# A change to a kernel

A Trainium2 kernel in raw Bass. Each change is traced through the code before it is run; then its result is given, and at the end why.

## The inputs

From the reference program:

~~~python
kernel_name = 'mk_decoder_postln_d4_seqx_r8_cb5e9e'
~~~

The reference program's inputs, by name, type and shape:

~~~text
x: float32 [32, 128, 128]
ctx_768: float32 [32, 77, 96]
mask_BxS_bf1: bool [32, 128]
mask_BxS2_bf1: bool [32, 77]
L0_attn_W_Q: float32 [32, 128, 32]
L0_attn_W_K: float32 [32, 128, 32]
L0_attn_W_V: float32 [256, 128, 1]
L0_attn_W_O: float32 [256, 1, 128]
L0_attn_b_Q: float32 [32, 32]
L0_attn_b_K: float32 [32, 32]
L0_attn_b_V: float32 [256, 1]
L0_attn_virtual_k: float32 [16, 32, 32]
L0_attn_virtual_v: float32 [16, 256, 1]
L0_xattn_Wq: float32 [128, 512]
L0_xattn_Wk: float32 [96, 512]
L0_xattn_Wv: float32 [96, 512]
L0_xattn_Wo: float32 [512, 128]
L0_xattn_bo: float32 [128]
L0_ffn_norm_scale: float32 [128]
L0_ffn_gate_w: float32 [128, 8]
L0_ffn_gate_b: float32 [8]
L0_ffn_mlp1_w: float32 [8, 128, 512]
L0_ffn_mlp1_b: float32 [8, 512]
L0_ffn_mlp2_w: float32 [8, 256, 128]
L0_ffn_mlp2_b: float32 [8, 128]
L1_attn_Wq: float32 [128, 128]
L1_attn_bq: float32 [128]
L1_attn_Wk: float32 [128, 128]
L1_attn_bk: float32 [128]
L1_attn_Wv: float32 [128, 128]
L1_attn_bv: float32 [128]
L1_attn_Wo: float32 [128, 128]
L1_attn_bo: float32 [128]
L1_xattn_w_q: float32 [128, 128]
L1_xattn_b_q: float32 [128]
L1_xattn_w_k: float32 [96, 128]
L1_xattn_b_k: float32 [128]
L1_xattn_w_v: float32 [96, 128]
L1_xattn_b_v: float32 [128]
L1_xattn_w_o: float32 [128, 128]
L1_xattn_b_o: float32 [128]
L1_ffn_router_w: float32 [128, 8]
L1_ffn_w1: float32 [8, 128, 128]
L1_ffn_w2: float32 [8, 128, 128]
L1_ffn_shared_gate_up: float32 [128, 256]
L1_ffn_shared_down: float32 [128, 128]
L1_ffn_shared_gate_w: float32 [128, 1]
L2_attn_Wq: float32 [128, 1024]
L2_attn_Wk: float32 [128, 1024]
L2_attn_Wv: float32 [128, 1024]
L2_attn_Wg: float32 [128, 1024]
L2_attn_bg: float32 [1024]
L2_attn_Wo: float32 [1024, 128]
L2_attn_ln1_w: float32 [128]
L2_attn_ln1_b: float32 [128]
L2_attn_ln2_w: float32 [128]
L2_attn_ln2_b: float32 [128]
L2_attn_W1: float32 [128, 512]
L2_attn_b1: float32 [512]
L2_attn_W2: float32 [512, 128]
L2_attn_b2: float32 [128]
L2_xattn_Wq: float32 [128, 128]
L2_xattn_Wk: float32 [96, 128]
L2_xattn_Wv: float32 [96, 128]
L2_xattn_W_film_in: float32 [128, 256]
L2_xattn_b_film_in: float32 [256]
L2_xattn_W_film_out: float32 [128, 256]
L2_xattn_b_film_out: float32 [256]
L2_xattn_g_norm_in: float32 [128]
L2_xattn_b_norm_in: float32 [128]
L2_xattn_g_norm_out: float32 [128]
L2_xattn_b_norm_out: float32 [128]
L2_xattn_g_ffn: float32 [128]
L2_xattn_b_ffn: float32 [128]
L2_xattn_W1: float32 [128, 512]
L2_xattn_b1: float32 [512]
L2_xattn_W2: float32 [512, 128]
L2_xattn_b2: float32 [128]
L2_xattn_log_dt: float32 [128]
L2_xattn_A_re: float32 [128, 64]
L2_xattn_A_im: float32 [128, 64]
L2_xattn_C_re: float32 [128, 64]
L2_xattn_C_im: float32 [128, 64]
L2_xattn_D_skip: float32 [128]
L2_xattn_mod_gate: float32 []
L2_ffn_Wg: float32 [128, 8]
L2_ffn_W1: float32 [8, 128, 512]
L2_ffn_b1: float32 [8, 512]
L2_ffn_W2: float32 [8, 512, 128]
L2_ffn_b2: float32 [8, 128]
L3_attn_Wq: float32 [128, 128]
L3_attn_bq: float32 [128]
L3_attn_Wk: float32 [128, 128]
L3_attn_bk: float32 [128]
L3_attn_Wv: float32 [128, 128]
L3_attn_bv: float32 [128]
L3_xattn_Wq: float32 [128, 128]
L3_xattn_bq: float32 [128]
L3_xattn_Wk: float32 [128, 96]
L3_xattn_bk: float32 [128]
L3_xattn_Wv: float32 [128, 96]
L3_xattn_bv: float32 [128]
L3_xattn_Wo: float32 [128, 128]
L3_xattn_bo: float32 [128]
L3_ffn_scale: float32 [128]
L3_ffn_centroids: float32 [8, 128]
L3_ffn_up_w: float32 [8, 128, 512]
L3_ffn_down_w: float32 [8, 256, 128]
~~~

## The kernel

This version passes the check below. Parts that the changes do not touch are left out, as marked.

~~~python
import math
from collections import namedtuple
from contextlib import ExitStack, contextmanager
import concourse.bass as bass
from concourse import mybir
ACT = mybir.ActivationFunctionType
ALU = mybir.AluOpType
AXX = mybir.AxisListType.X
F32 = mybir.dt.float32
U8 = mybir.dt.uint8
BF16 = mybir.dt.bfloat16
B_ALL = 32
P = 128
NB = 8
# ... lines 15 to 22 left out
def sublayer(nc, names):
    with ExitStack() as ctx:
# ... lines 25 to 33 left out
        for v in nums[1:] + [None]:
            if v is None or v != prev + 1:
                nc.gpsimd.sem_clear(range(first, prev + 1))
# ... lines 37 to 54 left out
def dve_ln_apply(nc, dve, E, s, k, src, dst, scale=None, shift=None):
# ... lines 56 to 70 left out
def dve_layernorm(nc, dve, E, s, k, src, dst, scale=None, shift=None):
# ... lines 72 to 75 left out
def act_layernorm(nc, act, E, s, k):
    act.wait_ge(s.ln_var, k + 1)
    nc.scalar.activation(E.ln_std[k % 8][:], E.ln_mv[k % 8][:, :, 1], ACT.Sqrt,
                         bias=E.eps5[:]).then_inc(s.ln_std, 1)
def act_rstd(nc, act, E, s, k):
    act.wait_ge(s.ln_var, k + 1)
    nc.scalar.activation(E.ln_std[k % 8][:], E.ln_mv[k % 8][:, :, 1], ACT.Ln, bias=E.eps5[:]).then_inc(s.ln_std, 1)
# ... lines 83 to 104 left out
    E.x_all = t("x_res", [P, B_ALL, P]); E.ctx_all = t("ctx_T", [DC, B_ALL, L])
    E.vmask_all = t("vmask8", [P, B_ALL, L], U8); E.tmask_all = t("tmask8", [P, B_ALL], U8)
    E.act_warm = t("act_warm", [P, 1])
    E.ln_stats = [t(f"ln_stats{i}", [P, GB, 6]) for i in range(8)]
    E.ln_mv = [t(f"ln_mv{i}", [P, GB, 2]) for i in range(8)]
    E.ln_std = [t(f"ln_std{i}", [P, GB]) for i in range(8)]
    E.ln_rstd = [t(f"ln_rstd{i}", [P, GB]) for i in range(8)]
    E.ps = ctx.enter_context(nc.psum_tensor("banks", [P, 8, 512], F32))
    def scratch(c):
        return lambda n, s: c.enter_context(nc.sbuf_tensor(f"{n}_{nc.next_id()}", s, F32))
    E.scratch = scratch
def l0_attn(nc, E):
    W, PS = E.w, E.ps
    NB = B_ALL
    H, D, DV, VK = 32, 32, 8, 16
    K = P + VK
    BV = H * 32
    SHIFT = [p if p % 16 >= 8 else p + 8 for p in range(32)]
    NJ = H * D // P
# ... lines 124 to 132 left out
    FIRST = ["X", "K0", "Q0", "V", "K1", "Q1", "K2", "Q2", "K3", "Q3"]
    def due(n):
        return [(item, n // NPR + 1) for item in TAKE[n % NPR]] if n // NPR + 1 < NP else []
    with sublayer(nc, "cst vkc one xt_ps xt kq_ps raw flip0 flip1 cosm sinm rot v_ps v s_ps mx sub_a sub ex pt_ps pt z_ps shuf lnz rz zt o_ps res" + LN) as (s, ctx):
# ... lines 137 to 152 left out
        place = {item: k for k, item in enumerate(order)}
# ... lines 154 to 175 left out
        with nc.Block() as block:
# ... lines 177 to 279 left out
            def _(act):
                nc.scalar.preload_act_table_set(EXP_LN)
                def take(item, p):
# ... lines 283 to 298 left out
                    bias = W.bq if a else W.bk
                    for jj in range(2):
                        ins = nc.scalar.activation(RAW[:, q % 2, a, jj, :], bank[:, jj * PTOK:(jj + 1) * PTOK], ACT.Identity,
                                                   bias=bias[:, 2 * r + jj:2 * r + jj + 1])
# ... lines 303 to 355 left out
            def _(dve):
# ... lines 357 to 394 left out
                def spread(m):
                    dve.wait_ge(s.z_ps, 2 * m + 2)
                    nc.vector.stream_shuffle(RZ[:, m % 2], z_of(m), SHIFT).then_inc(s.shuf, 1)
# ... lines 398 to 425 left out
def l0_xattn(nc, E, prefetch=()):
    W, PS = E.w, E.ps
    H, D = 8, 64
    NJ = H * D // P
# ... lines 430 to 433 left out
    with sublayer(nc, "xt_ps xt u_ps ua ud vz pz rb s_ps mx sub ex sm rz nm pt_ps pt zt_ps zt o_ps res w_ld" + LN) as (s, ctx):
# ... lines 435 to 449 left out
        def done(eng, u):
            if u % 2 == 0:
                eng.wait_ge(s.ua, u // 2 + 1)
            else:
                eng.wait_ge(s.ud, u // 2 + 1)
        with nc.Block() as block:
            @block.sync
            def _(sp):
                for dst, src in prefetch:
                    sp.dma_start(dst, src).then_inc(s.w_ld, 16)
                if prefetch:
                    sp.wait_ge(s.w_ld, 16 * len(prefetch))
# ... lines 462 to 605 left out
def moe(nc, E, kind, prefetch=(), store=None):
    W, PS = E.w, E.ps
    NB = B_ALL
# ... lines 609 to 615 left out
    NPAIR = NG // 2
# ... lines 617 to 628 left out
        gp, k = divmod(u, S)
# ... lines 630 to 641 left out
    place = {item: k for k, item in enumerate(order)}
    with sublayer(nc, "rm_stats rm_var rm_m2 rm_ms rm_std rm_rstd tn two xt_ps xt cn cn_ps cn_row lg_ps lg lgz m8 m8m rep sel sub ex "
# ... lines 644 to 679 left out
        with nc.Block() as block:
            @block.tensor
            def _(pe):
# ... lines 683 to 738 left out
                def down(u):
# ... lines 740 to 752 left out
                    if kind == "silu":
                        w2 = [W.sd[:] if e == NE else W.w2[:, e, :]]
                    else:
                        w2 = [W.w2[:, e, j, :] for j in range(hb)]
# ... lines 757 to 769 left out
                def bias(gp):
                    for g in (2 * gp, 2 * gp + 1):
                        pe.wait_ge(s.wtT, g + 1)
                        side_free(pe, f"B{g}")
                        for b in range(GB):
                            ins = nc.tensor.matmul(side(f"B{g}")[:, b * P:(b + 1) * P], WTT[:, g % 2, b * P:(b + 1) * P], W.b2, start=True, stop=True)
                        ins.then_inc(s.b2_ps, 1)
# ... lines 777 to 793 left out
            def _(sp):
                for dst, part in prefetch:
                    sp.dma_start(dst, part).then_inc(s.w_ld, 16)
                if prefetch:
                    sp.wait_ge(s.w_ld, 16 * len(prefetch))
# ... lines 799 to 807 left out
            def _(act):
                def root(gp):
                    act.wait_ge(s.rm_ms, gp + 1)
                    nc.scalar.activation(std[:, gp % 2], ms[:, gp % 2], ACT.Ln, bias=eps[:]).then_inc(s.rm_std, 1)
# ... lines 812 to 834 left out
                def final_root(gp):
                    act.wait_ge(s.f_var, gp + 1)
                    nc.scalar.activation(FLV[:], FMV[:, :, 1], ACT.Ln, bias=E.eps5[:]).then_inc(s.f_ln, 1)
# ... lines 838 to 869 left out
                for u, (e, g) in enumerate(units):
                    if u >= 2 and kind in ("gelu", "silu"):
                        act.wait_ge(s.y_ps, u - 1)
                    if kind == "gelu":
                        for j in range(4):
                            act.wait_ge(s.h_ps, first[u] + j + 1)
                            ins = nc.scalar.activation(HT[:, u % 2, j, :], PS[:, (first[u] + j) % 4, :], ACT.Gelu,
                                                       bias=W.b1[:, e, j:j + 1]).then_inc(s.act_done, 1)
# ... lines 878 to 970 left out
            def _(dve):
# ... lines 972 to 1118 left out
                if kind == "gated":
                    nc.vector.memset(HALF[:], -0.5)
                    nc.vector.tensor_tensor(CN[:], W.gw, W.gw, ALU.mult).then_inc(s.cn, 1)
                if kind == "swiglu":
                    nc.vector.tensor_copy(b1p[:], W.b1[:, :, 0, :])
                    nc.vector.tensor_scalar(b1lin[:], W.b1[:, :, 1, :], 1.0, None, ALU.add).then_inc(s.b1, 1)
                    dve.wait_ge(s.b1, 1)
# ... lines 1126 to 1172 left out
                dve.wait_ge(s.f_rs, NPAIR)
# ... lines 1174 to 1179 left out
SORTED = 8 * ROWS + 8 * P
ROW = 132
RESULTS = 2 * ROWS + (2 * B_ALL + 8) * P
def routed(nc, E, kind, rows, results, prefetch=(), store=None):
    W, PS = E.w, E.ps
    NB = B_ALL
# ... lines 1186 to 1188 left out
    NPAIR = NB // PB
    rms = kind in ("swiglu", "gated")
    K = 1 if kind == "gated" else 2
    NT = K * NB + NE - 1
    hb = {"swiglu": 2, "gelu": 4, "gated": 2}[kind]
    UP = 4 * P
    B1 = 4 if K == 2 else 0
    FIRST = UP + B1
# ... lines 1197 to 1200 left out
    LD, WB, ST, HELD = 8, 4, 4, 8
# ... lines 1202 to 1204 left out
    with sublayer(nc, "rm_stats rm_var rm_m2 rm_ms rm_std rm_rstd src xt_ps xt cn cn_ps cn_row lg_ps lg m8 m8m rep sel sub ex selx den rden wt "
# ... lines 1206 to 1221 left out
        BASE = sb("BASE", [P, NPAIR + 1, NE]); POS = sb("POS", [P, PB, NE]); IND = sb("IND", [P, PB, NE])
# ... lines 1223 to 1225 left out
        GE = sb("GE", [P, NT, NE]); GS = sb("GS", [P, NT, NE]); EJ = sb("EJ", [P, NT]); RW = sb("RW", [P, NT])
        LIM = sb("LIM", [P, NT]); AWAY = sb("AWAY", [P, NT]); DUMP = sb("DUMP", [P, NT])
        EJI = typed("EJI", [P, NT], mybir.dt.int32); RWI = typed("RWI", [P, NT], mybir.dt.int32)
        XR = sb("XR", [P, LD, ROW]); WR = sb("WR", [P, WB, STAGED]); XC = sb("XC", [P, 2, P]); HT = sb("HT", [P, 2, hb, P])
        T1 = sb("T1", [P, 2, 2, P]); T2 = sb("T2", [P, 2, 2, P]); T3 = sb("T3", [P, 2, 2, P])
        Y = sb("Y", [P, ST, P]); DST = typed("DST", [P, ST], mybir.dt.uint32)
        FST = sb("FST", [P, 2, GB, 6]); FMV = sb("FMV", [P, 2, GB, 2]); FLV = sb("FLV", [P, 2, GB]); FRS = sb("FRS", [P, 2, GB]); FNM = sb("FNM", [P, 2, GB])
# ... lines 1233 to 1238 stand in the diff
            return PS[:, g % 2, :]
        def logit_bank(gp):
            return PS[:, 2 + gp % 2, 0:PB * NE]
# ... lines 1242 to 1249 left out
        def held(eng, table, j, top):
            n = min(HELD, NT - j)
            regs = [eng.alloc_register(f"held{nc.next_id()}") for _ in range(n)]
            eng.load(regs, table[0:1, j:j + n])
            return [eng.snap(r, donate=True, min_val=0, max_val=top) for r in regs]
        def expert(e, part):
            return W.wall.rearrange("p e n -> p (e n)")[:, bass.ds(e * STAGED + part[0], part[1] - part[0])]
        def staged(eng, j):
            for who, sem in (("act", s.copy_act), ("pool", s.copy_pool), ("dve", s.copy_dve)):
                if who in copies:
                    eng.wait_ge(sem, j + 1)
        with nc.Block() as block:
            @block.tensor
            def _(pe):
# ... lines 1264 to 1289 left out
                def spread(gp):
                    pe.wait_ge(s.wt, gp + 1)
                    for g in (2 * gp, 2 * gp + 1):
                        if g >= 1:
                            pe.wait_ge(s.wtt, g)
                        for b in range(GB):
                            ins = nc.tensor.transpose(PS[0:NE, 6, b * P:(b + 1) * P], WT[:, gp % 2, (g % 2) * GB + b, :], E.ident)
                        ins.then_inc(s.wt_ps, 1)
                def bias(gp):
                    for g in (2 * gp, 2 * gp + 1):
                        pe.wait_ge(s.wtt, g + 1)
                        if g >= 1:
                            pe.wait_ge(s.base, g)
                        for b in range(GB):
                            ins = nc.tensor.matmul(PS[:, 7, b * P:(b + 1) * P], WTT[:, g % 2, b * P:(b + 1) * P], W.b2, start=True, stop=True)
                        ins.then_inc(s.b2_ps, 1)
# ... lines 1306 to 1334 left out
                pe.wait_ge(s.const, 2)
                for gp in range(NPAIR):
                    if gp + 1 < NPAIR:
                        turn(gp + 1)
# ... lines 1339 to 1347 stand in the diff
                for j in range(NT + 2):
                    if j < NT:
                        turn_rows(j)
                    if 1 <= j <= NT:
                        up(j - 1)
                    if j >= 2:
                        down(j - 2)
            @block.sync
            def _(sp):
                for dst, part in prefetch:
# ... lines 1358 to 1364 stand in the diff
                        sp.wait_ge(s.dst, j - LD + 1)
                        if K == 2:
                            sp.wait_ge(s.y_sb, j - LD + 1)
                    sp.dma_start(XR[:, j % LD, :], rows[bass.ds(at[j % HELD], P), :]).then_inc(loads[j % LD], 16)
# ... lines 1369 to 1375 stand in the diff
                if prefetch:
                    sp.wait_ge(s.w_ld, 16 * len(prefetch))
                if store is not None:
                    for g in range(NG):
# ... lines 1380 to 1383 left out
            def _(act):
                def root(gp):
                    act.wait_ge(s.rm_ms, gp + 1)
                    nc.scalar.activation(std[:, gp % 2], ms[:, gp % 2], ACT.Ln, bias=eps[:]).then_inc(s.rm_std, 1)
# ... lines 1388 to 1416 left out
                def columns_of_weights(gp):
                    for g in (2 * gp, 2 * gp + 1):
                        act.wait_ge(s.wt_ps, g + 1)
                        if g >= 2:
                            act.wait_ge(s.b2_ps, g - 1)
                        nc.scalar.copy(WTT[:, g % 2, :], PS[0:NE, 6, :]).then_inc(s.wtt, 1)
# ... lines 1423 to 1432 left out
                def bend(j):
# ... lines 1434 to 1438 left out
                    elif kind == "gelu":
                        if j >= 2:
                            act.wait_ge(s.y_ps, j - 1)
                        for c in range(4):
                            act.wait_ge(s.h_ps, 2 * j + 1 + c // 2)
                            ins = nc.scalar.activation(HT[:, j % 2, c, :], up_bank(j, c // 2)[:, (c % 2) * P:(c % 2 + 1) * P], ACT.Gelu,
                                                       bias=WR[:, j % WB, UP + c:UP + c + 1])
                        ins.then_inc(s.hid, 1)
                    else:
                        act.wait_ge(s.h_clip, 2 * j + 1)
                        if j >= 2:
                            act.wait_ge(s.hid, j - 1)
                        nc.scalar.activation(T2[:, j % 2], T1[:, j % 2], ACT.Silu, scale=SLOPE).then_inc(s.h_act, 1)
# ... lines 1452 to 1458 stand in the diff
                    nc.scalar.activation(FLV[:, g % 2], FMV[:, g % 2, :, 1], ACT.Ln, bias=E.eps5[:]).then_inc(s.f_ln, 1)
                    act.wait_ge(s.f_ln, g + 1)
                    nc.scalar.activation(FRS[:, g % 2], FLV[:, g % 2], ACT.Exp, scale=-0.5).then_inc(s.f_rs, 1)
                def final_apply(g):
                    act.wait_ge(s.f_nm, g + 1)
                    for b in range(GB):
                        x = E.x[:, g * GB + b, :]
                        ins = nc.scalar.activation(x, x, ACT.Identity, bias=FNM[:, g % 2, b:b + 1], scale=FRS[:, g % 2, b:b + 1])
# ... lines 1467 to 1472 left out
                for gp in range(NPAIR):
                    if gp + 1 < NPAIR:
                        if rms:
                            root(gp + 1)
                        source(gp + 1)
                    if K == 2:
# ... lines 1479 to 1486 stand in the diff
                for j in range(NT + 2):
                    if "act" in copies and j < NT:
                        if j % HELD == 0:
                            es = held(nc.scalar, EJI, j, NE - 1)
                        stage(j, es[j % HELD])
                    if rms and j < NT:
                        columns(j)
                    if 1 <= j <= NT:
# ... lines 1495 to 1504 left out
            def _(pool):
                def move(gp):
# ... lines 1507 to 1512 left out
                    for i in range(PB):
                        t = gp * PB + i
                        for k in range(K):
                            nc.gpsimd.indirect_dma_start(out=rows, out_offset=bass.IndirectOffsetOnAxis(ap=IDX[:, k, t:t + 1], axis=0),
                                                         in_=SRC[:, t, k, :], in_offset=None,
                                                         bounds_check=SORTED - 1, oob_is_err=False).then_inc(E.moved, 16)
# ... lines 1519 to 1523 left out
                def send(j):
                    pool.wait_ge(s.dst, j + 1)
                    pool.wait_ge(s.y_sb, j + 1)
                    nc.gpsimd.indirect_dma_start(out=results, out_offset=bass.IndirectOffsetOnAxis(ap=DST[:, j % ST:j % ST + 1], axis=0),
                                                 in_=Y[:, j % ST, :], in_offset=None,
                                                 bounds_check=RESULTS - 1, oob_is_err=False).then_inc(stored[j % ST], 16)
# ... lines 1530 to 1547 left out
            def _(dve):
# ... lines 1549 to 1646 left out
                def table():
                    dve.wait_ge(s.total, NPAIR)
                    nc.vector.tensor_tensor(CNT[:], BASE[:, NPAIR, :], E.ebase, ALU.subtract).then_inc(s.cnt, 1)
# ... lines 1650 to 1663 left out
                    nc.vector.tensor_tensor(GS[:], GE[:], bc(STEP[:].unsqueeze(1), [P, NT, NE]), ALU.mult).then_inc(s.gs, 1)
# ... lines 1665 to 1670 left out
                    nc.vector.scalar_tensor_tensor(RW[:], E.tileno[:, 0:NT], float(P), RW[:], ALU.mult, ALU.add).then_inc(s.row, 1)
# ... lines 1672 to 1675 left out
                def padding():
# ... lines 1677 to 1685 left out
                    nc.vector.tensor_tensor(GS[:], GE[:], bc(DIFF[:].unsqueeze(1), [P, NT, NE]), ALU.mult).then_inc(s.gd, 1)
# ... lines 1687 to 1689 left out
                    nc.vector.scalar_tensor_tensor(LIM[:], E.tileno[:, 0:NT], -float(P), LIM[:], ALU.mult, ALU.add).then_inc(s.lim1, 1)
                    dve.wait_ge(s.lim1, 1)
                    nc.vector.tensor_scalar(LIM[:], LIM[:], VEND[:, 0:1], E.part[:, 0:1], ALU.add, ALU.is_le).then_inc(s.lim, 1)
                    dve.wait_ge(s.lim, 1)
                    nc.vector.tensor_scalar(AWAY[:], LIM[:], FAR, None, ALU.mult).then_inc(s.far, 1)
# ... lines 1695 to 1701 stand in the diff
                    dve.wait_ge(s.t_ps, j + 1)
                    if j >= 2:
                        dve.wait_ge(s.h_ps, 2 * (j - 1))
                    nc.vector.tensor_copy(XC[:, j % 2, :], turned(j)).then_inc(s.xs, 1)
# ... lines 1706 to 1710 left out
                def clip(j):
                    b1 = WR[:, j % WB, UP:FIRST]
# ... lines 1713 to 1720 left out
                    for c in range(2):
                        ins = nc.vector.tensor_scalar(T3[:, j % 2, c, :], up_bank(j, 1)[:, c * P:(c + 1) * P], b1[:, 2 + c:3 + c], 8.0, ALU.add, ALU.min)
# ... lines 1723 to 1730 left out
                                                T1[:, j % 2].rearrange("p c q -> p (c q)"), ALU.mult).then_inc(s.hid, 1)
                    else:
                        dve.wait_ge(s.h_clip, 2 * j + 2)
                        nc.vector.scalar_tensor_tensor(HT[:, j % 2], T3[:, j % 2], -6.0, T2[:, j % 2], ALU.max, ALU.mult).then_inc(s.hid, 1)
# ... lines 1735 to 1741 stand in the diff
                        nc.vector.tensor_copy(Y[:, j % ST, :], down_bank(j)).then_inc(s.y_sb, 1)
                def combine(g):
                    if K == 1:
                        dve.wait_ge(fetched[g], 16)
# ... lines 1746 to 1768 left out
                if kind == "gated":
                    nc.vector.memset(HALF[:], -0.5)
                    nc.vector.tensor_tensor(CN[:], W.gw, W.gw, ALU.mult).then_inc(s.cn, 1)
# ... lines 1772 to 1778 left out
                nc.vector.tensor_scalar(DUMP[:], E.tileno[:, 0:NT], float(P), E.part[:, 0:1], ALU.mult, ALU.add).then_inc(s.const, 1)
# ... lines 1780 to 1805 left out
                for j in range(NT + 3):
# ... lines 1807 to 1813 left out
                    if 1 <= j <= NT:
# ... lines 1815 to 1817 left out
                        if kind != "gelu":
                            gate(j - 1)
                    if j >= 2 and j - 2 < NT and kind != "swiglu":
                        rows_out(j - 2)
                for g in range(NG + 1):
                    if g < NG:
                        combine(g)
# ... lines 1825 to 1835 stand in the diff
    H, D = 16, 8
    NG = B_ALL // GB
    KW = P + 1
    NW = P + H
    with sublayer(nc, "xt_ps xt q_ps k_ps v_ps mq rq kb mk eq ek qf kf v one kv_ps ks kvd n_ps den rz zn zt_ps zt o_ps rb res nb" + LN) as (s, ctx):
# ... lines 1841 to 1848 left out
        with nc.Block() as block:
# ... lines 1850 to 1915 left out
            def _(act):
                nc.scalar.preload_act_table_set(EXP_LN)
                act.wait_ge(s.nb, 1)
                for i in range(-1, NG + 2):
# ... lines 1920 to 1931 left out
                    if g < NG:
# ... lines 1933 to 1935 left out
                        nc.scalar.activation(EQ[:, g % 2, :], bank_q, ACT.Relu, scale=-1.0, bias=NB_Q[:]).then_inc(s.mq, 1)
                        if g >= 2:
                            act.wait_ge(s.n_ps, g - 1)
                        nc.scalar.activation(QF[:, g % 2, :], bank_q, ACT.Relu, bias=W.bq).then_inc(s.rq, 1)
# ... lines 1940 to 2023 left out
def xattn16(nc, E, prefetch=()):
    W, PS = E.w, E.ps
    NB = B_ALL
# ... lines 2027 to 2032 left out
    with sublayer(nc, "xt_ps xt k_ps k kd v_ps v one q_ps q s_ps mx sub ex sm rz nm pt_ps pt z_ps zt o_ps rb res w_ld" + LN) as (s, ctx):
# ... lines 2034 to 2046 left out
        place = {item: k for k, item in enumerate(order)}
# ... lines 2048 to 2061 left out
        with nc.Block() as block:
# ... lines 2063 to 2137 left out
            def _(act):
                nc.scalar.preload_act_table_set(EXP_LN)
                def unit(g, u):
# ... lines 2141 to 2146 left out
                    elif u == 1:
# ... lines 2148 to 2150 left out
                        nc.scalar.activation(KT[:, g % 2].rearrange("p b l -> p (b l)"), bank[:, 0:CG], ACT.Identity, bias=W.bk).then_inc(s.k, 1)
                    elif u == 3:
# ... lines 2153 to 2155 left out
                        nc.scalar.activation(QT[:, g % 2, :], bank, ACT.Identity, bias=W.bq).then_inc(s.q, 1)
# ... lines 2157 to 2201 left out
            def _(sp):
                for dst, src in prefetch:
                    sp.dma_start(dst, src).then_inc(s.w_ld, 16)
                if prefetch:
                    sp.wait_ge(s.w_ld, 16 * len(prefetch))
# ... lines 2207 to 2254 left out
def l3_xattn(nc, E, **kw): xattn16(nc, E, **kw)
def gla(nc, E):
    W, PS = E.w, E.ps
    NG = B_ALL // GB
    D, C, NJ = 64, 64, 8
# ... lines 2260 to 2273 left out
    with sublayer(nc, "pair st var lnv rs nm xn xt gb u eg lg lm sq1 sq2 c1 c2 ss1 ss2 ssm lss rn n1 n2 va exs kqd rt dece dec t1 t2 qdt at s1 "
                      "o1 ot res") as (s, ctx):
        sb = E.scratch(ctx)
        ST = sb("ST", [P, GB, 6]); MV = sb("MV", [P, GB, 2]); LV = sb("LV", [P, GB]); RS = sb("RS", [P, GB]); NM = sb("NM", [P, GB])
# ... lines 2278 to 2284 left out
        def rows(k):
# ... lines 2286 to 2293 left out
        def ready(eng, u):
            eng.wait_ge(s.pair, POS[u] + 1)
        def freed(eng, n, t):
            if n == "X":
                eng.wait_ge(s.xt, t + 1)
            elif n == "G":
                eng.wait_ge(s.gb, t + 1)
            elif n == "K1":
                eng.wait_ge(s.c1, t + 1)
            elif n == "K2":
                eng.wait_ge(s.c2, t + 1)
            elif n == "V":
                eng.wait_ge(s.va, t + 1)
            elif n == "T1":
                eng.wait_ge(s.t1, t + 1)
            elif n == "T2":
                eng.wait_ge(s.t2, t + 1)
            elif n == "ES":
                eng.wait_ge(s.exs, t + 1)
            elif n == "DF":
                eng.wait_ge(s.dece, t + 1)
            elif n == "SC":
                eng.wait_ge(s.at, t + 1)
            elif n == "QS":
                eng.wait_ge(s.qdt, t + 1)
                eng.wait_ge(s.s1, t + 1)
            elif n == "O":
                eng.wait_ge(s.ot, t + 1)
            else:
                eng.wait_ge(s.res, t + 1)
        with nc.Block() as block:
# ... lines 2325 to 2405 left out
            def _(act):
                nc.scalar.preload_act_table_set(EXP_LN)
                for n, t in ORDER:
# ... lines 2409 to 2411 left out
                    if n == "ap":
                        act.wait_ge(s.var, t + 1)
                        nc.scalar.activation(LV[:], MV[:, :, 1], ACT.Ln, bias=E.eps5[:]).then_inc(s.lnv, 1)
# ... lines 2415 to 2422 left out
                    elif n == "X":
# ... lines 2424 to 2426 left out
                        nc.scalar.activation(XT[:, p], pr[:, 0:GT], ACT.Identity, bias=W.ln1b, scale=W.ln1w).then_inc(s.xt, 1)
# ... lines 2428 to 2455 left out
                    elif n == "l":
                        act.wait_ge(s.eg, t + 1)
                        nc.scalar.activation(LA[:, p], LA[:, p], ACT.Ln, bias=E.one[:]).then_inc(s.lg, 1)
# ... lines 2459 to 2461 left out
                    elif n == "r":
# ... lines 2463 to 2465 left out
                        nc.scalar.activation(RN[:, p], SS[:, p], ACT.Exp, scale=-0.5, bias=E.ln2_20[:]).then_inc(s.rn, 1)
# ... lines 2467 to 2585 left out
def l2_tail(nc, E, A, M, u_dram, fo_dram):
# ... lines 2587 to 2601 left out
    place = {u: k for k, u in enumerate(units)}
    def bank(n, t):
        return PS[:, 4 + place[n, t] % 4, :]
    with sublayer(nc, "st_a var_a ln_a rs_a nm_a xn st_o var_o ln_o rs_o nm_o ex_ st_i var_i ln_i rs_i nm_i xi "
# ... lines 2606 to 2608 left out
        ST = sb("ST", [P, 3, 2, GB, 6]); MV = sb("MV", [P, 3, 2, GB, 2]); LV = sb("LV", [P, 3, 2, GB])
        RS = sb("RS", [P, 3, 2, GB]); NM = sb("NM", [P, 3, 2, GB])
# ... lines 2611 to 2625 left out
        def freed(eng, n, t):
            if n == "TX":
                eng.wait_ge(s.xt, t + 1)
            elif n == "TE":
                eng.wait_ge(s.xe, t + 1)
            elif n == "K":
                eng.wait_ge(s.k, t + 1)
            elif n == "V":
                eng.wait_ge(s.v, t + 1)
            elif n == "Q":
                eng.wait_ge(s.q, t + 1)
            elif n == "H":
                eng.wait_ge(s.hid, t + 1)
            elif n == "Y":
                eng.wait_ge(s.res, t + 1)
            elif n == "A":
                eng.wait_ge(s.at, t + 1)
            elif n == "C":
                eng.wait_ge(s.ct, t + 1)
            else:
                eng.wait_ge(s.fc, t + 1)
        with nc.Block() as block:
# ... lines 2648 to 2734 left out
            def _(act):
                def root(kind, g):
                    c, _, var, lnv, rs, _ = ln[kind]
                    act.wait_ge(var, g + 1)
                    nc.scalar.activation(LV[:, c, g % 2], MV[:, c, g % 2, :, 1], ACT.Ln, bias=E.eps5[:]).then_inc(lnv, 1)
# ... lines 2740 to 2747 left out
                for i in range(-3, NG + 1):
                    if 0 <= i + 2 < NG:
# ... lines 2750 to 2753 left out
                        nc.scalar.activation(XT[:], bank("TX", g), ACT.Identity, bias=A.ln2b, scale=A.ln2w).then_inc(s.xt, 1)
                        for j in range(NH):
# ... lines 2756 to 2758 left out
                            nc.scalar.activation(HT[:, j, :], bank("H", NH * g + j), ACT.Gelu, bias=A.fb1[:, j:j + 1]).then_inc(s.hid, 1)
# ... lines 2760 to 2936 left out
def s4d_kernel(nc, E, k_dram, prefetch=()):
    W, PS = E.w, E.ps
    NA, NJ = 8, 16
    NT = NJ + 2 * NA
    HD = P // 2
    DB = 512 // NJ
    with sublayer(nc, "dt dta ph0 ph kk kr r1 r2 rc er era si q1 q2 q3 q4 q5 q6 sin1 exp1 prod pq z m1 m2 g0 g k_ps ks0 ks1 zero k_st w_ld") as (s, ctx):
# ... lines 2944 to 2952 left out
        with nc.Block() as block:
# ... lines 2954 to 2991 left out
            def _(dve):
# ... lines 2993 to 3054 left out
                def factors(h):
# ... lines 3056 to 3062 left out
                    v.tensor_tensor(G[:, h], PH[:, h, :, NJ + NA:NT], bc(QC[:, at].unsqueeze(2), part), ALU.mult).then_inc(s.m2, 1)
# ... lines 3064 to 3080 left out
            def _(sp):
# ... lines 3082 to 3085 left out
                sp.wait_ge(s.w_ld, 16 * len(prefetch))
# ... lines 3087 to 3089 left out
def s4d_conv(nc, E, k_dram, u_dram, prefetch):
# ... lines 3091 to 3094 left out
    with sublayer(nc, "u0 u1 u2 u3 t0 t1 t2 ur_ps ur yt_ps yt y_ps y w_ld") as (s, ctx):
# ... lines 3096 to 3106 left out
        with nc.Block() as block:
            @block.sync
            def _(sp):
# ... lines 3110 to 3120 left out
                sp.wait_ge(s.w_ld, 16 * len(prefetch))
# ... lines 3122 to 3162 left out
def l2_close(nc, E, fo_dram, prefetch):
# ... lines 3164 to 3167 left out
    place = {u: k for k, u in enumerate(units)}
# ... lines 3169 to 3172 left out
    with sublayer(nc, "in0 in1 in2 fb m1 m2 st_a var_a ln_a rs_a nm_a xn tx xt h_ps hid y_ps rb xb res st_o var_o ln_o rs_o nm_o po g1 g2 "
# ... lines 3174 to 3177 left out
        ST = sb("ST", [P, 3, GB, 6]); MV = sb("MV", [P, 3, GB, 2]); LV = sb("LV", [P, 3, GB]); RS = sb("RS", [P, 3, GB]); NM = sb("NM", [P, 3, GB])
# ... lines 3179 to 3181 left out
        with nc.Block() as block:
            @block.sync
            def _(sp):
# ... lines 3185 to 3190 left out
                sp.wait_ge(s.w_ld, 16 * len(prefetch))
# ... lines 3192 to 3219 left out
            def _(act):
                def root(c, g, var, lnv, rs):
                    act.wait_ge(var, g + 1)
                    nc.scalar.activation(LV[:, c], MV[:, c, :, 1], ACT.Ln, bias=E.eps5[:]).then_inc(lnv, 1)
                    act.wait_ge(lnv, g + 1)
                    nc.scalar.activation(RS[:, c], LV[:, c], ACT.Exp, scale=-0.5).then_inc(rs, 1)
                for i in range(NG + 3):
# ... lines 3227 to 3237 left out
                    if i < NG:
# ... lines 3239 to 3247 left out
                        nc.scalar.activation(XT[:], bank("TX", g), ACT.Identity, bias=W.ln2b, scale=W.ln2w).then_inc(s.xt, 1)
                        for j in range(NH):
# ... lines 3250 to 3252 left out
                            nc.scalar.activation(HT[:, j, :], bank("H", NH * g + j), ACT.Gelu, bias=W.fb1[:, j:j + 1]).then_inc(s.hid, 1)
# ... lines 3254 to 3339 left out
def l3_attn(nc, E):
# ... lines 3341 to 3343 left out
    with sublayer(nc, "xt_ps xt q_ps q k_ps k v_ps v one s_ps mx sub ex pt_ps pt z_ps rz res" + LN) as (s, ctx):
# ... lines 3345 to 3349 left out
        with nc.Block() as block:
# ... lines 3351 to 3404 left out
            def _(act):
                nc.scalar.preload_act_table_set(EXP_LN)
                for i in range(-1, NG + 2):
# ... lines 3408 to 3419 left out
                    if g < NG:
# ... lines 3421 to 3423 left out
                        nc.scalar.activation(QT[:, g % 2, :], bank_q, ACT.Identity, bias=W.bq).then_inc(s.q, 1)
                        act.wait_ge(s.k_ps, g + 1)
                        nc.scalar.activation(KT[:, g % 2, :], bank_k, ACT.Identity, bias=W.bk).then_inc(s.k, 1)
# ... lines 3427 to 3472 left out
REGION = 14212
# ... lines 3474 to 3492 left out
def decoder(nc, dram, out):
    with ExitStack() as top:
        E = Environment()
        E.weights = {}
# ... lines 3497 to 3502 stand in the diff
        fo_dram = scratch_dram("film_dram", [P, B_ALL, 2 * P])
        sorted_rows = scratch_dram("sorted_rows", [SORTED, ROW])
        expert_results = scratch_dram("expert_results", [RESULTS, P])
        region = top.enter_context(nc.sbuf_tensor("weight_region", [P, REGION], F32))
# ... lines 3507 to 3511 left out
        def place(layers, at, end=REGION, own=None, own_keys=()):
            todo = []
            for layer in layers:
                w = {}
                for key, ap in dram.items():
                    if not key.startswith(layer + "__"):
                        continue
                    shape = list(ap.shape)
                    if key[len(layer) + 2:] in own_keys:
                        t = own.enter_context(nc.sbuf_tensor("sb_" + key, shape, F32))[:]
                    else:
                        t = region[0:shape[0], at:at + sized(ap)]
                        if len(shape) == 3:
                            t = t.rearrange("p (a b) -> p a b", a=shape[1])
                        elif len(shape) == 4:
                            t = t.rearrange("p (a b c) -> p a b c", a=shape[1], b=shape[2])
                        at += sized(ap)
                    w[key[len(layer) + 2:]] = t
                    todo.append((t, ap))
                E.weights[layer] = namedtuple("Weights", w)(**w)
            assert at <= end, (layers, at)
            return todo
# ... lines 3534 to 3542 left out
        E.ident, E.ones_row, E.eps5, E.eps6, E.one = c["ident"], c["ones_row"], c["eps5"], c["eps6"], c["one"]
        E.ln2_20, E.headmask, E.flip, E.mask4 = c["ln2_20"], c["headmask"], c["flip"], c["mask4"]
        E.before, E.ebase, E.tileno, E.part, E.rowno = c["before"], c["ebase"], c["tileno"], c["part"], c["rowno"]
        c, later = consts(top, "a_")
        E.blockmask = c["blockmask"]
        E.gla_sum, E.gla_after, E.gla_upto, E.gla_tril = c["gla_sum"], c["gla_after"], c["gla_upto"], c["gla_tril"]
        def run(layer, fn, **kw):
            E.w = E.weights[layer]
            fn(nc, E, **kw)
# ... lines 3552 to 3579 left out
        def chunks(name, *stages):
            with ExitStack() as bufs:
                E.r = bufs.enter_context(nc.sbuf_tensor("r_" + name, [P, NB, P], F32))
                E.xt = bufs.enter_context(nc.sbuf_tensor("xt_" + name, [P, NB * P], F32))
                for i in range(PASSES):
                    at = chunk(i)
                    for layer, fn, kw in stages:
                        run(layer, fn, **kw(i))
            whole()
        block_of = lambda a, n: a[n * ZROWS:(n + 1) * ZROWS].rearrange("(p q) d -> p (q d)", q=8)
        clean = [(block_of(sorted_rows, n), block_of(dram["zeros"], 0)) for n in range(SORTED // ZROWS)]
        nothing = lambda i: {}
        chunks("a", ("l0_xattn", l0_xattn, lambda i: {"prefetch": (list(l1_cross) if i == 0 else []) + clean[i::PASSES]}))
        run("l0_ffn", l0_ffn)
        run("l1_attn", l1_attn)
        run("l1_xattn", l1_xattn, prefetch=place(["l2_attn"], 0, RESID) + place(["l1_ffn"], RESID, 10253) + place(["l2_mix"], 11908))
        run("l1_ffn", l1_ffn)
        E.r_all = region[:, RESID:RESID + B_ALL * P].rearrange("p (b d) -> p b d", b=B_ALL)
        run("l2_attn", gla)
        l2_tail(nc, E, E.weights["l2_attn"], E.weights["l2_mix"], u_dram, fo_dram)
        E.y_all = region[:, REGION - B_ALL * P:REGION].rearrange("p (b d) -> p b d", b=B_ALL)
# ... lines 3601 to 3607 stand in the diff
def layout(i):
    import numpy as np
    col = lambda v: v.reshape(-1, 1)
    row = lambda v: v.reshape(1, -1)
    rep = lambda v: np.broadcast_to(v.reshape(1, -1), (P, v.size))
    split = lambda w: w.reshape(w.shape[0] // P, P, w.shape[1]).transpose(1, 0, 2)
    esplit = lambda w: w.reshape(w.shape[0], w.shape[1] // P, P, w.shape[2]).transpose(2, 0, 1, 3)
    d = {}
    def put(layer, **arrays):
        for k, a in arrays.items():
            d[f"{layer}__{k}"] = a
    g = lambda n: i["L0_attn_" + n]
    l0 = {}
    for n in "QK":
        l0["w" + n.lower()] = g("W_" + n).transpose(1, 0, 2).reshape(P, 1024)
        l0["b" + n.lower()] = g("b_" + n).reshape(8, P).T
# ... lines 3624 to 3638 left out
    put("l0_ffn", scale=col(g("norm_scale")), gw=g("gate_w"), gb=rep(g("gate_b")),
        w1=g("mlp1_w").reshape(8, P, 256, 2).transpose(1, 0, 3, 2), b1=g("mlp1_b").reshape(8, 2, P, 2).transpose(2, 0, 3, 1),
        w2=esplit(g("mlp2_w")), b2=g("mlp2_b"))
# ... lines 3642 to 3644 left out
    put("l1_xattn", wq=g("w_q"), wk=g("w_k"), wv=g("w_v"), wo=g("w_o"), bq=col(g("b_q")), bk=col(g("b_k")), bv=rep(g("b_v")), bo=rep(g("b_o")))
    g = lambda n: i["L1_ffn_" + n]
    put("l1_ffn", gw=np.concatenate([g("router_w"), g("shared_gate_w")], 1), w1=g("w1").transpose(1, 0, 2), w2=g("w2").transpose(1, 0, 2),
        sgu=g("shared_gate_up"), sd=g("shared_down"))
    g = lambda n: i["L2_attn_" + n]
    halves = lambda w: w.reshape(-1, 8, 2, 64).transpose(0, 2, 1, 3).reshape(-1, 1024)
    put("l2_attn", wq=halves(g("Wq")), wk=halves(g("Wk")), wv=halves(g("Wv")), wg=halves(g("Wg")), bg=rep(halves(g("bg"))), wo=split(g("Wo")),
        ln1w=col(g("ln1_w")), ln1b=col(g("ln1_b")),
        ln2w=col(g("ln2_w")), ln2b=col(g("ln2_b")), fw1=g("W1"), fb1=g("b1").reshape(4, P).T, fw2=split(g("W2")), fb2=rep(g("b2")))
    g = lambda n: i["L2_xattn_" + n]
    put("l2_mix", wq=g("Wq"), wk=g("Wk"), wv=g("Wv"), wf=np.concatenate([g("W_film_in"), g("W_film_out")], 1),
        bf=rep(np.concatenate([g("b_film_in"), g("b_film_out")])), gin=rep(g("g_norm_in")), bin=rep(g("b_norm_in")),
        mg=np.broadcast_to(g("mod_gate").reshape(1, 1), (P, 1)))
    twice = lambda w: np.tile(w.T, (2, 1))
    put("s4d", log_dt=rep(g("log_dt")), a_re=twice(g("A_re")), a_im=twice(g("A_im")), c_re=twice(g("C_re")), c_im=twice(g("C_im")), dskip=row(g("D_skip")))
# ... lines 3660 to 3666 stand in the diff
    put("l3_xattn", wq=g("Wq").T, wk=g("Wk").T, wv=g("Wv").T, wo=g("Wo").T, bq=col(g("bq")), bk=col(g("bk")), bv=rep(g("bv")), bo=rep(g("bo")))
    g = lambda n: i["L3_ffn_" + n]
    put("l3_ffn", scale=col(g("scale")), gw=g("centroids").T,
        wall=np.concatenate([g("up_w").transpose(1, 0, 2), esplit(g("down_w")).reshape(P, 8, 2 * P)], 2))
    d["x"] = i["x"].transpose(1, 0, 2)
    d["ctxT"] = i["ctx_768"].transpose(2, 0, 1)
    d["vmask"] = np.broadcast_to(i["mask_BxS2_bf1"].view(np.uint8)[None], (P, B_ALL, L))
    d["tmask"] = i["mask_BxS_bf1"].view(np.uint8).T
    d["zeros"] = np.zeros((ZROWS, ROW), np.float32)
    return {k: np.ascontiguousarray(a) for k, a in d.items()} | shape_constants()
def shape_constants():
    import numpy as np
    f = np.float32
    p, q = np.arange(P)[:, None], np.arange(P)[None]
    full = lambda v: np.full((P, 1), v, f)
    c = {"c_ident": np.eye(P, dtype=f), "c_ones_row": np.ones((1, P), f), "c_eps5": full(1e-5), "c_eps6": full(1e-6),
# ... lines 3683 to 3720 left out
~~~

## The check

Each version is built for the chip and then run in the instruction-level simulator with its race detector on. The run must end, and the outputs must be finite and agree with the reference within bounds. A version can fail by a data race, a semaphore race, a deadlock, NaN or inf, wrong values, a read of memory that it has not written, or a refusal by the build. The simulator fills memory that was never written with NaN and refuses most reads of bytes that still belong to an earlier tile. The race detector takes semaphore waits and drains, with what follows from them, as order. Queue order serves between TensorE's matmuls and transposes, except in the row-tile case below; on another engine it does not order a compute instruction's write after an earlier compute instruction's read, whatever the distance. It also counts as data races, when nothing orders them, two engines on one PSUM bank and 32-partition quadrant, reads included; two matmuls from different row tiles of one tiling mode into one bank and quadrant; and two Pool instructions in which different Q7 cores both read or both write the same 16 partitions, the cores being counted from each operand's start partition. A wait on an engine's compute instruction covers its earlier compute instructions. Most reads of SBUF or PSUM bytes last written under another tensor's name are refused, padding included.

## Change 1, to the kernel above

~~~diff
--- before.py
+++ after.py
@@ -1233,6 +1233,9 @@
         loads = (s.ld0, s.ld1, s.ld2, s.ld3, s.ld4, s.ld5, s.ld6, s.ld7)
         fetched = (s.g0, s.g1, s.g2, s.g3, s.g4, s.g5, s.g6, s.g7)
         stored = E.stored
+        MOVED, SENT = E.moved_before, E.stored_before
+        def sent(eng, o, n):
+            eng.wait_ge(stored[o], SENT[o] + 16 * n)
         def rows_of(g):
             return slice(g * GB, (g + 1) * GB)
         def turn_bank(g):
@@ -1339,9 +1342,12 @@
                     ranks(gp)
                     if gp + 1 < NPAIR:
                         logits(gp + 1)
-                    if K == 2:
-                        spread(gp)
-                        bias(gp)
+                    if K == 2 and gp:
+                        spread(gp - 1)
+                        bias(gp - 1)
+                if K == 2:
+                    spread(NPAIR - 1)
+                    bias(NPAIR - 1)
                 pe.wait_ge(s.total, NPAIR)
                 if K == 2:
                     pe.wait_ge(s.base, NG)
@@ -1358,7 +1364,7 @@
                     sp.dma_start(dst, part).then_inc(s.w_ld, 16)
                 sp.wait_ge(s.tab, 1)
                 at = held(nc.sync, RWI, 0, SORTED - P)
-                sp.wait_ge(E.moved, 16 * K * NB)
+                sp.wait_ge(E.moved, MOVED + 16 * K * NB)
                 for j in range(NT):
                     if j >= LD:
                         sp.wait_ge(s.t_ps, j - LD + 1)
@@ -1369,7 +1375,7 @@
                     if (j + 1) % HELD == 0 and j + 1 < NT:
                         at = held(nc.sync, RWI, j + 1, SORTED - P)
                 for o in range(ST):
-                    sp.wait_ge(stored[o], 16 * len(range(o, NT, ST)))
+                    sent(sp, o, len(range(o, NT, ST)))
                 took = results[0:K * ROWS].rearrange("(k p t) d -> p k (t d)", k=K, p=P)
                 for g in range(NG):
                     sp.dma_start(G[:, g], took[:, :, g * GT:(g + 1) * GT]).then_inc(fetched[g], 16)
@@ -1452,7 +1458,7 @@
                 def rows_out(j):
                     act.wait_ge(s.y_ps, j + 1)
                     if j >= ST:
-                        act.wait_ge(stored[j % ST], 16 * (j // ST))
+                        sent(act, j % ST, j // ST)
                     nc.scalar.activation(Y[:, j % ST, :], down_bank(j), ACT.Identity, scale=XR[:, j % LD, P + 1:P + 2]).then_inc(s.y_sb, 1)
                 def final_root(g):
                     act.wait_ge(s.f_var, g + 1)
@@ -1479,8 +1485,10 @@
                         soften(gp)
                     if gp + 1 < NPAIR:
                         take(gp + 1)
-                    if K == 2:
-                        columns_of_weights(gp)
+                    if K == 2 and gp:
+                        columns_of_weights(gp - 1)
+                if K == 2:
+                    columns_of_weights(NPAIR - 1)
                 act_table(nc, E, ACT.Gelu if kind == "gelu" else ACT.Silu)
                 if "act" in copies:
                     act.wait_ge(s.tab, 1)
@@ -1695,7 +1703,7 @@
                 def destination(j):
                     dve.wait_ge(loads[j % LD], 16 * (j // LD + 1))
                     if j >= ST:
-                        dve.wait_ge(stored[j % ST], 16 * (j // ST))
+                        sent(dve, j % ST, j // ST)
                     nc.vector.tensor_scalar(DST[:, j % ST:j % ST + 1], XR[:, j % LD, P:P + 1], AWAY[:, j:j + 1], DUMP[:, j:j + 1],
                                             ALU.add, ALU.min).then_inc(s.dst, 1)
                 def columns(j):
@@ -1735,7 +1743,7 @@
                 def rows_out(j):
                     dve.wait_ge(s.y_ps, j + 1)
                     if j >= ST:
-                        dve.wait_ge(stored[j % ST], 16 * (j // ST))
+                        sent(dve, j % ST, j // ST)
                     if K == 2:
                         nc.vector.tensor_scalar(Y[:, j % ST, :], down_bank(j), XR[:, j % LD, P + 1:P + 2], None, ALU.mult).then_inc(s.y_sb, 1)
                     else:
@@ -1825,11 +1833,11 @@
                         final_stats(g)
                     if g >= 1:
                         final_shift(g - 1)
-        for h in (E.moved, *E.stored):
-            nc.gpsimd.sem_clear(range(h.num, h.num + 1))
+    E.moved_before = MOVED + 16 * K * NB
+    E.stored_before = [n + 16 * len(range(o, NT, ST)) for o, n in enumerate(SENT)]
 def l0_ffn(nc, E, **kw): moe(nc, E, "swiglu", **kw)
 def l1_ffn(nc, E, **kw): moe(nc, E, "silu", **kw)
-def l2_ffn(nc, E, **kw): moe(nc, E, "gelu", **kw)
+def l2_ffn(nc, E, **kw): routed(nc, E, "gelu", **kw)
 def l3_ffn(nc, E, **kw): routed(nc, E, "gated", **kw)
 def l1_attn(nc, E):
     W, PS = E.w, E.ps
@@ -3497,6 +3505,7 @@
         alloc_common(nc, top, E)
         E.moved = top.enter_context(nc.semaphore("moved"))
         E.stored = [top.enter_context(nc.semaphore(f"stored{o}")) for o in range(4)]
+        E.moved_before, E.stored_before = 0, [0] * 4
         scratch_dram = lambda n, shape: nc.dram_tensor(n, shape, F32, kind="Internal").ap()
         k_dram = scratch_dram("s4d_k_dram", [P, 2 * P])
         u_dram = scratch_dram("s4d_u_dram", [P, B_ALL, P])
@@ -3601,7 +3610,7 @@
         close, experts = place(["l2_ffw"], 0), place(["l2_ffn"], FFW, REGION - B_ALL * P)
         s4d_conv(nc, E, k_dram, u_dram, close)
         run("l2_ffw", l2_close, fo_dram=fo_dram, prefetch=experts)
-        run("l2_ffn", l2_ffn, prefetch=place(["l3_attn", "l3_xattn"], REGION - B_ALL * P))
+        run("l2_ffn", l2_ffn, rows=sorted_rows, results=expert_results, prefetch=place(["l3_attn", "l3_xattn"], REGION - B_ALL * P))
         run("l3_attn", l3_attn)
         run("l3_xattn", l3_xattn, prefetch=place(["l3_ffn"], 0, 10542))
         run("l3_ffn", l3_ffn, store=out, rows=sorted_rows, results=expert_results)
@@ -3660,7 +3669,9 @@
     put("l2_ffw", ln2w=col(g("g_ffn")), ln2b=col(g("b_ffn")), gout=rep(g("g_norm_out")), bout=rep(g("b_norm_out")),
         fw1=g("W1"), fb1=g("b1").reshape(4, P).T, fw2=split(g("W2")), fb2=rep(g("b2")))
     g = lambda n: i["L2_ffn_" + n]
-    put("l2_ffn", gw=g("Wg"), w1=g("W1").transpose(1, 0, 2), b1=g("b1").reshape(8, 4, P).transpose(2, 0, 1), w2=esplit(g("W2")), b2=g("b2"))
+    put("l2_ffn", gw=g("Wg"),
+        b2=g("b2"),
+        wall=np.concatenate([g("W1").transpose(1, 0, 2), g("b1").reshape(8, 4, P).transpose(2, 0, 1), esplit(g("W2")).reshape(P, 8, 4 * P)], 2))
     g = lambda n: i["L3_attn_" + n]
     put("l3_attn", wq=g("Wq").T, wk=g("Wk").T, wv=g("Wv").T, bq=col(g("bq")), bk=col(g("bk")), bv=rep(g("bv")))
     g = lambda n: i["L3_xattn_" + n]
~~~

### Trace

**Step 1. Hunks in order.**
- `MOVED`, `SENT`, `sent(...)`: base counts for `E.moved` and the four `stored` semaphores.
- PE loop: `spread` and `bias` (banks 6 and 7, `WT`, `WTT`, `wt_ps`, `b2_ps`) move one pair later, with a tail for `NPAIR - 1`.
- Sync: the `E.moved` wait and the four `stored` waits get the bases.
- ACT `rows_out`, DVE `destination`, DVE `rows_out`: the `stored` waits get the bases.
- ACT loop: `columns_of_weights` moves one pair later, with a tail.
- End of `routed`: two `sem_clear` targets go and the bases advance.
- `l2_ffn` becomes `routed(..., "gelu")`. The decoder sets bases to 0 and passes `sorted_rows` and `expert_results`.
- Layout: `w1`, `b1`, `w2` of `l2_ffn` become one `wall`.

**Step 2. Sizes for gelu.** `K = 2`, so `NT = 2*32 + 8 - 1 = 71`, `hb = 4`, `UP = 512`, `B1 = 4`, `FIRST = 516`. The printed `results` size is `2*ROWS + (2*32+8)*P`, so its tail holds 72 dump tiles, enough for 71. The caller's table `E.tileno[:, 0:NT]` has a width built in omitted lines.

**Step 3. Packed weights.** Does `wall` match the offsets?
- `W1.transpose(1,0,2)` is [128, 8, 512].
- `b1` becomes [128, 8, 4], at columns 512 to 515; gelu's bias reads `UP + c`, c = 0..3.
- `esplit(W2)` is [128, 8, 4, 128], reshaped to [128, 8, 512], columns 516 to 1027.

A row is 1028 columns per expert. `expert(e, part)` multiplies by `STAGED`, set in omitted lines. Region use was 8 + 4096 + 32 + 4096 + 128 = 8360 columns; now 8 + 128 + 8*1028 = 8360. The placement assertion sees the same size. `W.b2` is still its own [8, 128] operand on partitions 0 to 7, matching `WTT`.

**Step 4. Counts of the kept semaphores.** Does a wait in L3 pass on L2's increments?
- L2: `MOVED = 0`, wait at 16*2*32 = 1024. L3: base 1024, wait at 1024 + 512 = 1536.
- `stored` in L2: 71 sends over 4 slots give 18, 18, 18, 17, so 288, 288, 288, 272. L3 adds these as `SENT[o]`.
- First reuse, `j = 4`: `sent(dve, 0, 1)` waits `SENT[0] + 16`, the first send of that slot. Middle, `j = 33`: slot 1, 8 sends, `SENT[1] + 128`. Last of L2, `j = 70`: slot 2, 17 sends, 272; the final Sync wait takes 288.

Can a later DMA fill an earlier count on the same semaphore? The Trainium skill's DMA page warns that two DMAs in flight on one semaphore make an intermediate count ambiguous. Here `send(j)` needs `y_sb` of `j`, and `rows_out(j)` waits all earlier sends of that slot, so a slot never has two in flight. `moved` is awaited only at its full total. The removed clear is replaced by cumulative values, and every printed wait on `moved` and `stored` carries its base.

**Step 5. PE and ACT order after the shift.** Does bank 6 or `WTT` now cycle?
- PE iteration 0 does `turn(1)`, `ranks(0)`, `logits(1)`, nothing else. Iteration 1 ends with `spread(0)`, `bias(0)`.
- `spread(0)`: g = 0 writes bank 6 freely; g = 1 waits `wtt >= 1`.
- ACT at its iteration 1 runs `columns_of_weights(0)`: g = 0 waits `wt_ps >= 1`, g = 1 waits 2; neither needs `b2_ps`.
- `bias(0)`: `wtt >= 1`, then `wtt >= 2` and `base >= 1`.
- `spread(1)`: g = 2 waits `wtt >= 2`, g = 3 waits 3. ACT g = 2 waits `b2_ps >= 1`, g = 3 waits 2, both from `bias(0)`, which precedes on PE.
- Tail: with groups of four, `NPAIR = 4`; `spread(3)` has g = 6, 7, and ACT's tail matches it, before `act_table`.

Each bank-6 write follows the ACT copy through `wtt`, and each bank-7 write follows DVE through `base`. Those two engine pairs hold no cycle.

**Step 6. DVE's part.** Does DVE wait for `b2_ps` of pair `gp` before making what PE needs for `ranks(gp + 1)`? That would now stop the machine, because `bias(gp)` comes after `ranks(gp+1)` and `logits(gp+2)`. The DVE pair loop is in omitted lines and the diff leaves it unchanged. The printed new order on PE and ACT is consistent with a DVE that consumes bias a pair late. The reuse wait on `WT[:, gp % 2]` is omitted too: `spread(gp - 2)` stands before `ranks(gp)` on PE, so such a wait could be met. Neither can be decided from print.

**Step 7. Tile loop for gelu.**
- `HT[:, j % 2]` is rewritten at `j = 2` after `y_ps >= 1`, which is `down(0)`. At `j = 70` the wait is 69. The four activations each wait `2*j + 1 + c//2`, and the last increments `hid`, covering its earlier ones.
- `rows_out` runs on DVE because the kind is not swiglu. It reads PSUM and SBUF and writes SBUF, which is legal.
- `XR` slot at `j = 8`: Sync waits `t_ps >= 1`, `dst >= 1`, `y_sb >= 1`. The last covers the weight read at `P + 1`.
- `held`: `j = 64` gives `n = min(8, 7) = 7`. Register supply for nine batches is not stated anywhere printed.

**Step 8. DRAM reuse by L3.** `clean` zeroes `sorted_rows` once. L2 reads padding rows as zeros. L3 finds L2's old rows in its padding: are they harmful? They are finite, and `destination` adds `AWAY` to them and takes the minimum with `DUMP`. The data columns only feed dumped tiles. L3 reads `results[0:ROWS]`, all rewritten by its own tokens. L2's reads of both buffers complete behind `loads` and `fetched`, and the two calls are separate blocks with others between.

**Step 9. Space.** `WR` is 4*1028*4 = 16448 B if `STAGED` is 1028; `SRC` (shape unprinted) would carry two copies for K = 2. `G` and others are in omitted lines, so the total cannot be formed. Growth is considerable, leaving a build risk.

**Step 10. Weighing.** No printed line shows a fault. The riskiest new access is the reuse of `moved` and `stored` without a clear, closed by `SENT[o] + 16 * n` and `MOVED + 16 * K * NB`. The unclosed risks are a DVE ordering cycle in the pair loop, register supply and SBUF space. The forecast is a pass.

Verdict before the run: it passes the check (chance of passing: 69 in 100).

### Result

The version passed the check.

## Why change 1 passed

A near version failed with a semaphore race:

~~~text
SemaphoreRace: Pool (I-50761) drains, which waits for semaphore $100 moved to reach 1536, the software DGE's count for the DMAs it queued on it, but the semaphore is at 512 after being decremented or cleared without a dma_reset: on hardware Pool is still waiting (dma_reset the semaphore before clearing it).
~~~

From that version to this one (the hunks that bear on the fault; 4 others are left out):

~~~diff
--- before.py
+++ after.py
@@ -1234,4 +1234,7 @@
         fetched = (s.g0, s.g1, s.g2, s.g3, s.g4, s.g5, s.g6, s.g7)
         stored = E.stored
+        MOVED, SENT = E.moved_before, E.stored_before
+        def sent(eng, o, n):
+            eng.wait_ge(stored[o], SENT[o] + 16 * n)
         def rows_of(g):
             return slice(g * GB, (g + 1) * GB)
@@ -1362,5 +1365,5 @@
                 sp.wait_ge(s.tab, 1)
                 at = held(nc.sync, RWI, 0, SORTED - P)
-                sp.wait_ge(E.moved, 16 * K * NB)
+                sp.wait_ge(E.moved, MOVED + 16 * K * NB)
                 for j in range(NT):
                     if j >= LD:
@@ -1831,6 +1834,6 @@
                     if g >= 1:
                         final_shift(g - 1)
-        for h in (E.moved, *E.stored):
-            nc.gpsimd.sem_clear(range(h.num, h.num + 1))
+    E.moved_before = MOVED + 16 * K * NB
+    E.stored_before = [n + 16 * len(range(o, NT, ST)) for o, n in enumerate(SENT)]
 def l0_ffn(nc, E, **kw): moe(nc, E, "swiglu", **kw)
 def l1_ffn(nc, E, **kw): moe(nc, E, "silu", **kw)
@@ -3503,4 +3506,5 @@
         E.moved = top.enter_context(nc.semaphore("moved"))
         E.stored = [top.enter_context(nc.semaphore(f"stored{o}")) for o in range(4)]
+        E.moved_before, E.stored_before = 0, [0] * 4
         scratch_dram = lambda n, shape: nc.dram_tensor(n, shape, F32, kind="Internal").ap()
         k_dram = scratch_dram("s4d_k_dram", [P, 2 * P])
~~~

The easiest break is the second call of `routed` on shared DMA semaphores. L2 now queues 32·2 moves on `E.moved`, 16·2·32 = 1024, and L3 queues 16·1·32 = 512 more. The near version kept `nc.gpsimd.sem_clear(range(h.num, h.num + 1))` after each call and waited for call-local counts. Its clear set the semaphore back, but not the software DGE's count of queued DMAs. The message shows it: a Pool drain expects 1024 + 512 = 1536 and finds 512.

The passing version removes the clear and carries the total: `E.moved_before = MOVED + 16 * K * NB`, with Sync waiting on `MOVED + 16 * K * NB`. Semaphore and DGE count then agree at 1536. `SENT[o] + 16 * n` does the same for the four `stored` semaphores; L2 leaves 288, 288, 288 and 272 there. No message shows a `stored` failure: the near version cleared those four too, but its message names only `moved`.

The rule comes from the message: a semaphore used by software-DGE DMAs may not be cleared without a `dma_reset` if later software-DGE DMAs use it. The kernel before the change had the same clear. Likely it was safe because only `l3_ffn` called `routed`, last, so no later DMA used these semaphores.

The trace in hindsight. The forecast was right. Step 4 decided it: 1024, then a wait for 1536, one send in flight per slot. It showed the cumulative waits are consistent, but not why the clear had to go, namely the DGE's own count, which the near version's run shows.
Step 8 is false in "The data columns only feed dumped tiles": `AWAY[:, j:j+1]` and `DUMP[:, j:j+1]` act per partition, so padding rows are dumped singly and may share a tile with real rows.
Step 1 miscounts in "two `sem_clear` targets go": the removed loop over `(E.moved, *E.stored)` cleared five semaphores, `moved` and the four `stored`.
These numbers recount correctly: 8360 columns, 18/18/18/17 sends, 16448 B.
Steps 6 and 9 rested on left-out lines. The result settles for the build and simulator the DVE order, register supply and SBUF space; it settles nothing about the chip.

To carry over. When a function that queues Pool software-DGE DMAs on a shared semaphore gains a second call, check that no clear without `dma_reset` lies between the calls and, where nothing is cleared between them, that every wait carries the earlier calls' total.
